# A change to a kernel

A Trainium2 kernel in raw Bass. Each change is traced through the code before it is run; then its result is given, and at the end why.

## The inputs

The reference program's inputs, by name, type and shape:

~~~text
x: float32 [4, 256, 128]
ctx_512: float32 [4, 256, 64]
L0_attn_in_w_cls: float32 [384, 128]
L0_attn_in_b_cls: float32 [384]
L0_attn_out_w_cls: float32 [128, 128]
L0_attn_out_b_cls: float32 [128]
L0_attn_in_w_loc: float32 [384, 128]
L0_attn_in_b_loc: float32 [384]
L0_attn_out_w_loc: float32 [128, 128]
L0_attn_out_b_loc: float32 [128]
L0_xattn_Wk: float32 [128, 128]
L0_xattn_bk: float32 [128]
L0_xattn_Wq: float32 [128, 128]
L0_xattn_bq: float32 [128]
L0_xattn_Wv: float32 [128, 128]
L0_xattn_bv: float32 [128]
L0_xattn_Wck: float32 [64, 128]
L0_xattn_bck: float32 [128]
L0_xattn_Wcq: float32 [128, 128]
L0_xattn_bcq: float32 [128]
L0_xattn_Wcv: float32 [64, 128]
L0_xattn_bcv: float32 [128]
L0_xattn_Wp: float32 [128, 128]
L0_xattn_bp: float32 [128]
L0_ffn_norm_weight: float32 [128]
L0_ffn_router_weight: float32 [16, 128]
L0_ffn_router_bias: float32 [16]
L0_ffn_fc1_weight: float32 [16, 512, 128]
L0_ffn_fc1_bias: float32 [16, 512]
L0_ffn_fc2_weight: float32 [16, 128, 512]
L0_ffn_fc2_bias: float32 [16, 128]
L1_attn_w_ln_z: float32 [128, 128]
L1_attn_b_ln_z: float32 [128]
L1_attn_w_dt: float32 [128, 128]
L1_attn_b_dt: float32 [128]
L1_attn_w_y: float32 [128, 128]
L1_attn_b_y: float32 [128]
L1_attn_w_yact: float32 [128, 128]
L1_attn_b_yact: float32 [128]
L1_attn_h0: float32 [128]
L1_attn_w_fc: float32 [512, 128]
L1_attn_b_fc: float32 [512]
L1_attn_w_fcact: float32 [512, 128]
L1_attn_b_fcact: float32 [512]
L1_attn_w_out: float32 [128, 512]
L1_attn_b_out: float32 [128]
L1_attn_g_sio: float32 [128]
L1_attn_g_ffn: float32 [128]
L1_xattn_Wq: float32 [128, 128]
L1_xattn_bq: float32 [128]
L1_xattn_Wk: float32 [64, 128]
L1_xattn_bk: float32 [128]
L1_xattn_Wv: float32 [64, 128]
L1_xattn_bv: float32 [128]
L1_xattn_Wo: float32 [128, 128]
L1_xattn_bo: float32 [128]
L1_ffn_Wr: float32 [128, 8]
L1_ffn_W1: float32 [8, 128, 192]
L1_ffn_W2: float32 [8, 192, 128]
L1_ffn_W3: float32 [8, 128, 192]
~~~

## The kernel

This version passes the check below. Parts that the changes do not touch are left out, as marked.

~~~python
import concourse.bass as bass
from concourse import mybir
from collections import namedtuple
from contextlib import ExitStack
F32 = mybir.dt.float32
BF16 = mybir.dt.bfloat16
U32 = mybir.dt.uint32
ALU = mybir.AluOpType
ACT = mybir.ActivationFunctionType
AX = mybir.AxisListType
BATCH, SEQ, D = 4, 256, 128
CTX_D = 64
HEADS, HD = 16, 8
WIN = 16
P = 128
TILES = BATCH * SEQ // P
TOK = BATCH * SEQ
QT = SEQ // P
# ... lines 19 to 69 left out
def memory(nc, ctx):
    m = Core()
    m.ctx = ctx
# ... lines 73 to 76 left out
    m.dve_done, m.dve_count = ctx.enter_context(nc.semaphore("dve_done")), [0]
    def sb(name, shape, dt=F32):
        return ctx.enter_context(nc.sbuf_tensor(name, shape, dt))
    m.sb = sb
    m.bank = [ctx.enter_context(nc.psum_tensor(f"bank{i}", [P, 512], F32)) for i in range(8)]
# ... lines 82 to 112 left out
    m.rem = sb("rem", [P, 2 * SEQ])
# ... lines 114 to 125 left out
    m.mv = sb("mv", [P, TILES, 2])
    m.rstd = sb("rstd", [P, TILES])
    m.veps = sb("veps", [P, TILES])
    m.rms = sb("rms", [P, TILES])
# ... lines 130 to 135 left out
def row(m, name):
    return m.rows[:, ROWS.index(name), :]
# ... lines 138 to 149 left out
def chain(engine, sem, count=None):
    count = [0] if count is None else count
    def link(ins):
        count[0] += 1
        ins.then_inc(sem, 1)
        engine.wait_ge(sem, count[0])
    return link
class ClassToken:
    def __init__(self, nc, m, dram, ctx):
        self.nc, self.m, self.dram = nc, m, dram
        def sem(n):
            m.stage_sems.append(nc.alloc_semaphore("pre_" + n))
            return m.stage_sems[-1]
# ... lines 163 to 182 left out
    def sync(self, sp, slot):
# ... lines 184 to 197 left out
        if slot in S_LOADS:
            i = S_LOADS.index(slot)
            if i == 0:
                sp.wait_ge(self.m1_full, self.m1_no["cls", 1] + 1)
# ... lines 202 to 259 left out
    def tensor(self, pe, slot):
        m, t, B = self.m, self.nc.tensor, self.m.bank
# ... lines 262 to 281 left out
        if slot == S_CLS[2]:
            pe.wait_ge(self.halves, len(H128) + len(H64))
            pe.wait_ge(self.m1_read, self.m1_no["cls", 0])
# ... lines 285 to 289 left out
        if slot == S_CLS[3]:
            pe.wait_ge(self.m1_read, self.m1_no["cls", 1])
# ... lines 292 to 296 left out
        if slot == S_CLS[4]:
            pe.wait_ge(self.m1_read, self.m1_no["cls", 2])
# ... lines 299 to 302 left out
    def scalar(self, act, slot):
        m, s, B = self.m, self.nc.scalar, self.m.bank
        link = chain(act, self.achain, self.act_count)
# ... lines 306 to 308 left out
        if slot == S_CLS[0] + 1:
            act.wait_ge(self.s_q, 1)
            link(s.activation(self.q4[:, :], B[3][:, 0:BATCH], ACT.Identity, bias=scol(m, "cls_q"), scale=SCALE))
            for c in range(2):
                act.wait_ge(self.s_k, c + 1)
                s.activation(self.kc[:, 512 * c:512 * c + 512], B[c][:, :], ACT.Identity,
                             bias=col(m, "cls_k")).then_inc(self.s_ke, 1)
        if slot == S_CLS[1] + 5:
            act.wait_ge(self.s_nm, 1)
            for b in range(BATCH):
                link(s.activation(self.pc[:, b, :], B[3 + b // 2][0:HEADS, (b % 2) * SEQ:(b % 2 + 1) * SEQ], ACT.Exp,
                                  bias=self.negm[:, b:b + 1], accum_out=self.den[:, b:b + 1]))
            s.copy(self.rd[:, :], self.den[:, :]).then_inc(self.s_ex, 1)
    def vector(self, dve, slot):
        m, v, B = self.m, self.nc.vector, self.m.bank
        link = chain(dve, m.dve_done, m.dve_count)
        if slot == 0:
            for side, value in ((0, 0.0), (1, BF16_ONES)):
                v.memset(m.stack_sides[:, :, side, :], value).then_inc(self.rest, 1)
# ... lines 328 to 330 left out
        if slot == S_CLS[0] + 1:
# ... lines 332 to 335 left out
            v.tensor_tensor(self.qblk[:, :, :], self.hmask[:, :].unsqueeze(1).broadcast_to([P, BATCH, HEADS]),
                            self.q4[:, :].unsqueeze(2).broadcast_to([P, BATCH, HEADS]), ALU.mult).then_inc(self.s_qe, 1)
            dve.wait_ge(self.in_rows, 16)
            for c in range(2):
                dve.wait_ge(self.s_v, 4 * c + 4)
                v.tensor_tensor(self.vc[:, 4 * c:4 * c + 4, :], B[2 + 3 * c][:, :].rearrange("p (t e) -> p t e", e=D),
                                row(m, "cls_v").unsqueeze(1).broadcast_to([P, 4, D]), ALU.add).then_inc(self.s_ve, 1)
# ... lines 343 to 351 left out
        if slot == S_CLS[1] + 6:
            dve.wait_ge(self.s_ex, 1)
            link(v.reciprocal(self.negm[:, :], self.rd[:, :]))
            v.tensor_tensor(self.pc[:, :, :], self.pc[:, :, :], self.negm[:, :].unsqueeze(2).broadcast_to([HEADS, BATCH, SEQ]),
                            ALU.mult).then_inc(self.s_pn, 1)
        if slot == S_CLS[2] + 1:
            dve.wait_ge(self.m1_full, self.m1_no["cls", 0] + 1)
            v.tensor_copy(self.pcT[:, :, :], B[7][:, 0:TILES * HEADS].rearrange("p (t h) -> p t h", h=HEADS)).then_inc(self.m1_read, 1)
        if slot == S_CLS[3] + 1:
            dve.wait_ge(self.m1_full, self.m1_no["cls", 1] + 1)
            v.tensor_tensor(self.cx[:, :, :], B[7][:, 0:BATCH * HEADS].rearrange("p (b h) -> p b h", h=HEADS),
                            self.hmask[:, :].unsqueeze(1).broadcast_to([P, BATCH, HEADS]), ALU.mult).then_inc(self.m1_read, 1)
            dve.wait_ge(self.m1_read, self.m1_no["cls", 1] + 1)
            v.tensor_reduce(self.cc[:, :], self.cx[:, :, :], AX.X, ALU.add).then_inc(self.s_cxe, 1)
        if slot == S_CLS[4] + 1:
            dve.wait_ge(self.m1_full, self.m1_no["cls", 2] + 1)
            v.tensor_tensor(m.cls_z[:, :, :], B[7][0:1, :].rearrange("p (b d) -> p b d", d=D),
                            m.x[0][0:1, 0:TILES:QT, :], ALU.add).then_inc(self.m1_read, 1)
            dve.wait_ge(self.m1_read, self.m1_no["cls", 2] + 1)
            link(v.tensor_tensor(m.cls_z[:, :, :], m.cls_z[:, :, :],
                                 row(m, "cls_o")[0:1].unsqueeze(1).broadcast_to([1, BATCH, D]), ALU.add))
S_QK, S_QKE, S_HIGH, S_SPLIT = 0, 1, 2, 3
S_SHIFT, S_V, S_VE = 34, 7, 8
S_MAX, S_HEAD = 16, 38
S_EV = 57
Chain = namedtuple("Chain", "ott yt out norm x1t")
OTT, YT, OUT, NORM, X1T = range(5)
NEAR, FAR, LAST = Chain(59, 61, 63, 66, 67), Chain(60, 62, 65, 69, 71), Chain(60, 62, 64, 67, 68)
S_FIRST = 4
# ... lines 381 to 387 stand in the diff
F_FIRST = 12
S_CLS = (1, 5, 38, 42, 46)
FC_PARTS = 16
S_PICK = 50
S_LOGITS = tuple(16 * n + (FAR, LAST)[n == BATCH - 1].x1t + 2 for n in range(BATCH))
S_WEIGHTS = 16 + FAR.x1t + 5
# ... lines 394 to 406 stand in the diff
def q_then_k(parts, a, b):
    view = parts[:, :, :, :]
    (row, _), (term, _), (half, _), _ = view.ap
    return bass.AP(view.tensor, view.offset + term * a, [[row, P], [term * (b - a) + half, 2], [1, SEQ]])
def stack_rows(m, n, h, side, rows):
    base = P // 2 * (h // HALF)
    return m.stack[n % 4][base:base + rows, h % HALF, side, :]
def keep_warm(nc, m, bank, times):
    for _ in range(times):
        nc.tensor.matmul(bank[:, :], m.identb[:, :], m.causal_qk[:, 0:4, :], start=True, stop=True)
# ... lines 417 to 420 left out
def scaled_variance(nc, out, var, eps):
    return nc.gpsimd.tensor_scalar(out, var, 1.0 + eps, LN_EPS * eps, ALU.mult, ALU.add)
# ... lines 423 to 430 left out
def attention_pipeline(nc, m, jobs, tag, max_banks, side=None, then=None, cleared=False, fill=16, dve_first=False, tight=False):
    ctx = ExitStack()
    sides = side(ctx) if side else []
    NJ = len(jobs)
    start = [16 * n for n in range(NJ)]
    def lead(n):
        if n == 0:
            return 0
        return -S_FIRST if jobs[n].out_of is not None and jobs[n - 1].out_of is None else PRE
    begin = [start[n] - lead(n) for n in range(NJ)]
    slots = start[-1] + FAR.x1t + 3
    B = m.bank
    NMX, NST = max_banks, 5 - max_banks
# ... lines 444 to 446 left out
    steps = [NEAR if tight and n == 0 else LAST if then and n == NJ - 1 else FAR for n in range(NJ)]
# ... lines 448 to 450 left out
    def kept_by(engine, n, heads=HEADS):
# ... lines 452 to 462 left out
    m1_no = {(s, n): i for i, (_, s, n) in enumerate(m1)}
    with ctx:
        def sem(n):
            m.stage_sems.append(nc.alloc_semaphore(tag + n))
            return m.stage_sems[-1]
        m0_full, m0_read, m1_full, m1_read = sem("m0_full"), sem("m0_read"), sem("m1_full"), sem("m1_read")
        stack = [sem(f"stack{i}") for i in range(4)]
        shift = [sem(f"shift{i}") for i in range(4)]
        high_in, split, v_in = sem("high_in"), sem("split"), sem("v_in")
        max_mm, max_read, scores, exps, pv_done = sem("max_mm"), sem("max_read"), sem("scores"), sem("exps"), sem("pv_done")
        nm_split, nm_rem, nmT_in = sem("nm_split"), sem("nm_rem"), sem("nmT_in")
        ot_in, y_ready, yT_in, x1_ready, x1T_in = sem("ot_in"), sem("y_ready"), sem("yT_in"), sem("x1_ready"), sem("x1T_in")
        res_ready, var_ready, rstd_ready, veps_ready = sem("res_ready"), sem("var_ready"), sem("rstd_ready"), sem("veps_ready")
        ones_in, kept, kept_dve = sem("ones_in"), sem("kept"), sem("kept_dve")
        window, xs_ready = sem("window"), sem("xs_ready")
        for part in sides:
# ... lines 479 to 496 left out
        def late(slot, step, more=0):
# ... lines 498 to 506 left out
        def shift_rows(sp, n):
            sp.wait_ge(nmT_in, n + 1)
            for part in range(2):
                sp.dma_start(m.stack[n % 4][SHIFT_ROW + part:P:P // 2, :, 0, :],
                             m.nmT[n % 2][HEADS * part:HEADS * (part + 1), :]).then_inc(shift[n % 4], 16)
# ... lines 512 to 522 left out
        def _(sp):
# ... lines 524 to 533 left out
            for n in range(max(NJ - 4, 0), NJ):
                sp.wait_ge(shift[n % 4], 32 * (n // 4 + 1))
# ... lines 536 to 538 left out
        def _(pool):
            g = nc.gpsimd
            two = [P, 2, SEQ]
            def splitting(n, step):
# ... lines 543 to 548 left out
                rem = m.rem[:, :].rearrange("p (c t) -> p c t", c=2)
                if step == 0:
                    pool.wait_ge(high_in, n + 1)
                    g.tensor_tensor(parts[:, 4], src, parts[:, 0], ALU.subtract).then_inc(split, 1)
                if step == 1:
                    g.tensor_copy(parts[:, 3:6:2, 0, :], parts[:, 0, 0:1, :].broadcast_to(two)).then_inc(split, 1)
                    g.tensor_copy(parts[:, 1:3, 1, :], parts[:, 0, 1:2, :].broadcast_to(two)).then_inc(split, 1)
# ... lines 556 to 558 left out
                if step == 3:
                    g.tensor_tensor(rem, src, parts[:, 0], ALU.subtract).then_inc(split, 1)
                if step == 4:
                    pool.wait_ge(split, TERMS * n + 5)
                    g.tensor_tensor(q_then_k(parts, 2, 5), rem, parts[:, 4], ALU.subtract).then_inc(split, 1)
# ... lines 564 to 618 left out
        def _(pe):
            t = nc.tensor
            for slot in range(slots):
# ... lines 622 to 653 left out
                if n is not None:
# ... lines 655 to 658 left out
                    for k in range(QT):
                        lo = j.b * SEQ + k * P
# ... lines 661 to 740 left out
                for k in range(QT):
                    n, r = inside(slot, S_PV + k)
                    if n is not None and r % 4 == 0:
# ... lines 744 to 760 left out
                        for a, b in zip(cuts, cuts[1:]):
                            for i in range(4):
                                h = 4 * g + i
                                lo = (g // 2) * SEQ
# ... lines 765 to 773 left out
        def _(act):
            s = nc.scalar
            for slot in range(slots):
# ... lines 777 to 779 left out
                if n is not None:
# ... lines 781 to 785 left out
                    s.activation(m.qk32[n % 2][:, SEQ:2 * SEQ], M0[:, SEQ:2 * SEQ], ACT.Identity,
                                 bias=j.cols[1]).then_inc(m0_read, 1)
# ... lines 788 to 794 left out
                if n is not None:
# ... lines 796 to 799 left out
                    act.wait_ge(m0_read, m0_no["shift", n] + 1)
                    s.sem_inc(nmT_in, 1)
                n = late(slot, YT, 1)
                if n is not None and jobs[n].out:
                    act.wait_ge(m0_full, m0_no["yt", n] + 1)
                    if out_no[n]:
                        prev = outs[out_no[n] - 1]
                        act.wait_ge(m1_full, m1_no["a_out", prev] + 1)
                    s.copy(m.yT[:, :], M0[:, 0:SEQ]).then_inc(m0_read, 1)
                    act.wait_ge(m0_read, m0_no["yt", n] + 1)
                    s.sem_inc(yT_in, 1)
                n = late(slot, X1T, 1)
                if n is not None and n in x1ts:
# ... lines 813 to 816 left out
                    s.sem_inc(x1T_in, 1)
                n = at(slot, S_EV)
                if n is not None:
                    act.wait_ge(pv_done, 4 * n + 4)
# ... lines 821 to 824 left out
                if n is not None:
                    c = 16 * n + h
                    act.wait_ge(scores, c + 1)
                    if c >= 8:
                        act.wait_ge(pv_done, (c - 8) // 4 + 1)
# ... lines 830 to 834 left out
        def _(dve):
            v = nc.vector
            link = chain(dve, m.dve_done, m.dve_count)
            def split_first():
                src, parts = m.qk32[0][:, :].rearrange("p (c t) -> p c t", c=2), m.qkl[0]
                rem = m.rem[:, :].rearrange("p (c t) -> p c t", c=2)
                two = [P, 2, SEQ]
                dve.wait_ge(high_in, 1)
                v.tensor_tensor(parts[:, 4], src, parts[:, 0], ALU.subtract).then_inc(split, 1)
                v.tensor_copy(parts[:, 3:6:2, 0, :], parts[:, 0, 0:1, :].broadcast_to(two)).then_inc(split, 1)
                v.tensor_copy(parts[:, 1:3, 1, :], parts[:, 0, 1:2, :].broadcast_to(two)).then_inc(split, 1)
                dve.wait_ge(split, 1)
                v.tensor_copy(q_then_k(parts, 1, 3), parts[:, 4]).then_inc(split, 1)
                v.tensor_tensor(rem, src, parts[:, 0], ALU.subtract).then_inc(split, 1)
                dve.wait_ge(split, 5)
                v.tensor_tensor(q_then_k(parts, 2, 5), rem, parts[:, 4], ALU.subtract).then_inc(split, 1)
# ... lines 851 to 854 left out
            for slot in range(slots):
# ... lines 856 to 860 left out
                if n is not None:
                    j = jobs[n]
                    dve.wait_ge(m1_full, m1_no["v", n] + 1)
                    if n >= 4:
                        dve.wait_ge(pv_done, 4 * (n - 3))
# ... lines 866 to 871 left out
                    ins.then_inc(m1_read, 1)
                    dve.wait_ge(m1_read, m1_no["v", n] + 1)
                    v.sem_inc(v_in, 1)
# ... lines 875 to 880 left out
                if n is not None:
# ... lines 882 to 896 left out
                    v.sem_inc(y_ready, 1)
                n = late(slot, OUT, 1)
                if n is not None and jobs[n].out:
                    j = jobs[n]
                    o, i = j.out, out_no[n]
                    dve.wait_ge(m1_full, m1_no["a_out", n] + 1)
                    dve.wait_ge(res_ready, i + 1)
                    ts = slice(QT * j.b, QT * j.b + QT)
                    v.tensor_tensor(m.z[:, :, :], M1[:, 0:SEQ].rearrange("p (q d) -> p q d", q=QT),
                                    m.xres[:, ts, :], ALU.add).then_inc(m1_read, 1)
                    dve.wait_ge(m1_read, m1_no["a_out", n] + 1)
# ... lines 908 to 913 left out
                    ins.then_inc(var_ready, 1)
                n = late(slot, NORM)
                if n is not None and jobs[n].out:
                    j = jobs[n]
                    dve.wait_ge(rstd_ready, out_no[n] + 1)
                    dve.wait_ge(var_ready, out_no[n] + 1)
# ... lines 920 to 929 left out
                if n is not None:
# ... lines 931 to 936 left out
                    v.tensor_tensor(parts[:, :, HEADS:2 * HEADS], x[:, :, :], parts[:, :, 0:HEADS],
                                    ALU.subtract).then_inc(nm_split, 1)
                n, r = inside(slot, S_MAX)
# ... lines 940 to 948 left out
            if then:
                then.vector_on(dve)
def layer0_attention(nc, m, dram):
    with ExitStack() as ctx:
        rec = recurrence(nc, m, dram, ctx)
        m.late_hid = rec.hid[1]
        choice = expert_choice(nc, m, dram, ctx, rec)
        jobs = []
        for b in range(BATCH):
            j = Job(LOCAL, b, "local", m.xT[0], m.xT[0], P, (h128(m, "loc_q"), h128(m, "loc_k"), w128(m, "loc_v")),
                    (scol(m, "loc_q"), col(m, "loc_k")), row(m, "loc_v"),
                    out=dict(w=w128(m, "loc_o"), bias="loc_o", x=m.x[0], y=m.x[1], xT=m.xT[1], cls=True, wait=None))
            j.out_of = None
            jobs.append(j)
        for b in range(BATCH):
            j = Job(CAUSAL, b, "self", m.xT[1], m.xT[1], P, (h128(m, "self_q"), h128(m, "self_k"), w128(m, "self_v")),
                    (scol(m, "self_q"), col(m, "self_k")), row(m, "self_v"))
            j.out_of = b + 1
            jobs.append(j)
            j = Job(FULL, b, "cross", m.xT[1], m.ctxT, CTX_D, (h128(m, "cross_q"), h64(m, "cross_k"), w64(m, "cross_v")),
                    (scol(m, "cross_q"), col(m, "cross_k")), row(m, "cross_v"), first=True,
                    out=dict(w=w128(m, "self_o"), bias="self_o", x=m.x[1], y=m.x[2], xT=None, cls=False, wait=b + 1))
            j.out_of = b + 1
            jobs.append(j)
        attention_pipeline(nc, m, jobs, "l0_", max_banks=3, side=lambda c: [ClassToken(nc, m, dram, c), choice], then=choice,
                           fill=F_FIRST, tight=True)
def layer1_cross(nc, m, router, last_norm, top2):
    jobs = []
    for b in range(BATCH):
        j = Job(FULL, b, "enc", m.xT[1], m.ctxT, CTX_D, (h128(m, "enc_q"), h64(m, "enc_k"), w64(m, "enc_v")),
                (scol(m, "enc_q"), col(m, "enc_k")), row(m, "enc_v"),
# ... lines 980 to 986 stand in the diff
    sb = lambda n, s, d=F32: ctx.enter_context(nc.sbuf_tensor("moe_" + n, s, d))
    B = m.bank
    a = m.arena
    bf = lambda lo, n: a[:, lo:lo + n].bitcast(BF16)
    onehot = bf(0, 4096).rearrange("p (t s) -> p t s", t=TILES)
    onehotT = bf(4096, 4096).rearrange("p (r t) -> p r t", r=PAIRS)
    fc2 = a[:, 8192:16384].rearrange("p (e f d) -> p e f d", e=E0, f=FT)
    xn = a[:, 16384:17408].rearrange("p (t d) -> p t d", t=TILES)
    xnl = bf(17408, 1536).rearrange("p (l t d) -> p l t d", l=3, t=TILES)
# ... lines 996 to 1037 left out
    xn_ready, xnT_mm, xnT_in, lg_mm, lg_in = [sem(n) for n in ("xn_ready", "xnT_mm", "xnT_in", "lg_mm", "lg_in")]
    lgT_mm, lgT_in, pos_ready, posT_mm, posT_in, pos_out, slotted = [sem(n) for n in (
        "lgT_mm", "lgT_in", "pos_ready", "posT_mm", "posT_in", "pos_out", "slotted")]
    spread = [sem(f"spread{k}") for k in range(PAIRS // 2)]
    pos_rows = nc.dram_tensor("pos_rows", (E0, TOK), BF16).ap()
    xnl_ready, oh_ready, xe_mm, xe_in, gl_ready, gs_mm, gs_in = [sem(n) for n in (
# ... lines 1044 to 1050 stand in the diff
    part.uses = ([(S_NORM_COL, "norm_col", 0)] + [(slot, "xs", k) for k, (slot, _, _) in enumerate(S_TURN)]
                 + [(slot, "routed", k) for k, (slot, _) in enumerate(S_ROUTED)])
    def sync(sp, slot):
        if slot == S_ROUTER:
            sp.wait_ge(padded, 2)
# ... lines 1056 to 1062 left out
    def sync_on(sp):
        sp.wait_ge(part.pv_done, 12 * BATCH)
# ... lines 1065 to 1080 left out
    def gpsimd(pool, slot):
        g = nc.gpsimd
        link = chain(pool, pchain, pool_count)
        if slot == S_ROUTER - 2:
            g.memset(wr[:, :], 0.0).then_inc(padded, 1)
            g.memset(rb[:, :], 0.0).then_inc(padded, 1)
# ... lines 1087 to 1093 left out
        link(g.tensor_scalar(pm64[:, :], pmod[:, :], float(CAP + 1), -float(CAP), ALU.is_ge, ALU.mult))
# ... lines 1095 to 1097 left out
        g.memset(fact[:, :], 0.0).then_inc(const, 1)
        for matrix, quarters in ((before_it, range(1, BATCH)), (of_expert, range(1 - BATCH, BATCH))):
            link(g.memset(matrix[:, :], 0.0))
            for q in quarters:
                link(g.affine_select(out=matrix[:, :], in_=matrix[:, :], compare_op=ALU.not_equal, fill=1.0,
# ... lines 1103 to 1120 stand in the diff
        nc.clear_and_free_semaphores(m.stage_sems)
        m.stage_sems = []
        for k in range(4):
            ts = slice(2 * k, 2 * k + 2)
            pool.wait_ge(var_ready, k + 1)
            link(scaled_variance(nc, m.veps[:, ts], m.mv[:, ts, 1], RMS_EPS))
            g.tensor_tensor(m.rms[:, ts], m.veps[:, ts], m.eps[:, 0:1].broadcast_to([P, 2]), ALU.pow).then_inc(rms_ready, 1)
# ... lines 1128 to 1133 left out
    def routed(bank, sequences, done):
        for b in sequences:
            ins = nc.tensor.matmul(bank[QUARTER * b:QUARTER * (b + 1), 0:SEQ], wr[:, :], xnT[:, b * SEQ:(b + 1) * SEQ], start=True, stop=True)
        ins.then_inc(done, 1)
    def tensor(pe, slot):
        t, M1 = nc.tensor, B[7]
# ... lines 1140 to 1145 stand in the diff
                pe.wait_ge(part.xs_ready, hi // QT)
                turned(M1, lo, hi, part.m1_full)
        for k, (at, sequences) in enumerate(S_ROUTED):
            if slot == at:
                pe.wait_ge(r_in, 16 + 16 * BATCH)
                pe.wait_ge(part.m1_read, part.m1_no["routed", k])
# ... lines 1152 to 1157 stand in the diff
        routed(B[1], (BATCH - 1,), lg_mm)
        pe.wait_ge(lg_in, 1)
        for q in range(QT):
            t.transpose(B[4][:, q * P:(q + 1) * P], logits[:, q * P:(q + 1) * P], m.ident[:, :]).then_inc(lgT_mm, 1)
        pe.wait_ge(drawn, 1)
        keep_warm(nc, m, B[7], F_ROUTE)
        pe.wait_ge(counted, 1)
        pe.wait_ge(const, 5)
        t.matmul(B[2][:, 0:2], before_it[:, :], ranks[:, :, SEQ - 1], start=True, stop=False, skip_group_check=True)
        t.matmul(B[2][:, 1:2], of_expert[:, :], ranks[:, 0, SEQ - 1:SEQ], start=False, stop=True, skip_group_check=True).then_inc(count_mm, 1)
        pe.wait_ge(pos_ready, 1)
# ... lines 1169 to 1175 stand in the diff
                for l in range(3):
                    ins = t.matmul(B[c][:, :], xnl[:, l, i, :], onehot[:, i, 512 * c:512 * c + 512],
                                   start=(i == 0 and l == 0), stop=(i == TILES - 1 and l == 2))
                if i == TILES - 1:
                    ins.then_inc(xe_mm, 1)
        keep_warm(nc, m, B[7], F_EXPERT)
# ... lines 1182 to 1208 left out
        for r in range(PAIRS):
            if r >= 2:
                pe.wait_ge(h_in, r - 1)
            for half in range(2):
                keep_warm(nc, m, B[7], F_EXPERT)
# ... lines 1214 to 1236 left out
    def scalar(act, slot):
        s, M1 = nc.scalar, B[7]
        if slot == S_NORM_COL + 1:
            act.wait_ge(part.m1_full, part.m1_no["norm_col", 0] + 1)
            s.copy(norm_col[:, :], M1[:, 0:1]).then_inc(part.m1_read, 1)
            act.wait_ge(part.m1_read, part.m1_no["norm_col", 0] + 1)
        for k, (at, lo, hi) in enumerate(S_TURN):
            if slot == at + 1:
                act.wait_ge(part.m1_full, part.m1_no["xs", k] + 1)
                weighed_by_norm(M1, lo, hi).then_inc(part.m1_read, 1)
        for k, (at, sequences) in enumerate(S_ROUTED):
            if slot == at + 1:
                act.wait_ge(r_in, 16 + 16 * BATCH)
                act.wait_ge(part.m1_full, part.m1_no["routed", k] + 1)
                with_bias(M1, sequences).then_inc(part.m1_read, 1)
# ... lines 1252 to 1274 left out
    def vector(dve, slot):
        v = nc.vector
        link = chain(dve, m.dve_done, m.dve_count)
        if slot == S_DRAW:
            dve.wait_ge(part.m1_read, part.m1_no["routed", 1] + 1)
# ... lines 1280 to 1285 left out
            if slot == at:
                draw(link, three, pooled[:, 0:CAP], three, i)
    def vector_on(dve):
        v = nc.vector
        link = chain(dve, m.dve_done, m.dve_count)
        for i in range(len(S_MERGE), CAP // 8):
# ... lines 1292 to 1297 stand in the diff
                v.sem_inc(drawn, 1)
        dve.wait_ge(const, 5)
        for b in range(BATCH):
            link(v.tensor_copy(fact[QUARTER * b:QUARTER * b + E0, 0:1], highest[:, CAP - 1:CAP]))
        for k, op in enumerate((ALU.is_gt, ALU.is_equal)):
            link(v.tensor_scalar(compared[:, k, :], logits, fact[:, 0:1], None, op))
        for k in range(2):
            link(v.tensor_tensor_scan(ranks[:, k, :], ones[:, :], compared[:, k, :], 0.0, ALU.mult, ALU.add))
        v.sem_inc(counted, 1)
        dve.wait_ge(count_mm, 1)
        link(v.tensor_copy(fact[:, 1:3], B[2][:, 0:2]))
        for k in range(2):
            link(v.scalar_tensor_tensor(out=placed[:, k, :], in0=ranks[:, k, :], scalar=fact[:, 1 + k:2 + k], in1=compared[:, k, :],
                                        op0=ALU.add, op1=ALU.mult))
        link(v.tensor_scalar(kept, placed[:, 1, :], float(CAP), None, ALU.is_le))
        link(v.tensor_tensor(kept, kept, placed[:, 1, :], ALU.mult))
# ... lines 1314 to 1320 left out
        v.tensor_tensor(by_tile(lgT[:, :, :]), lt, top.unsqueeze(3).broadcast_to([P, BATCH, QT, E0]), ALU.subtract).then_inc(lgT_in, 1)
# ... lines 1322 to 1324 left out
        for i in range(TILES):
            v.tensor_tensor(onehot[:, i, :].rearrange("p (e s) -> p e s", e=E0),
                            iota_s[:, :].unsqueeze(1).broadcast_to([P, E0, CAP]),
                            posT[:, i, :].unsqueeze(2).broadcast_to([P, E0, CAP]), ALU.is_equal).then_inc(oh_ready, 1)
# ... lines 1329 to 1332 left out
        def bias_in(r):
# ... lines 1334 to 1336 left out
            v.tensor_tensor(hid[r % 2][:, :, :, :].rearrange("p o f c -> p (o f) c"),
                            B[r % 2][:, :].rearrange("p (g c) -> p g c", c=CAP),
                            b1[:, 2 * r:2 * r + 2, :].rearrange("p o f -> p (o f)").unsqueeze(2).broadcast_to([P, 2 * FT, CAP]),
                            ALU.add).then_inc(h_in, 1)
        def softmax():
# ... lines 1342 to 1344 left out
            link(v.tensor_tensor(gate[:, :, :], gate[:, :, :], inv[:, :].unsqueeze(2).broadcast_to([P, TILES, E0]), ALU.mult))
# ... lines 1346 to 1353 left out
        def gate_terms():
# ... lines 1355 to 1357 left out
            v.tensor_tensor(gl[:, :, 2, :], grem[:, :, :], gl[:, :, 1, :], ALU.subtract).then_inc(gl_ready, 1)
# ... lines 1359 to 1371 left out
        def y_terms(c):
            rs = slice(4 * c, 4 * c + 4)
            rem = m.x[1][:, rs, :]
# ... lines 1375 to 1377 left out
            v.tensor_tensor(ygl[:, 2, rs], rem, ygl[:, 1, rs], ALU.subtract).then_inc(ygl_ready, 1)
# ... lines 1379 to 1400 left out
        def spread_of(k):
# ... lines 1402 to 1406 left out
            ins.then_inc(var_ready, 1)
        def norm_out(k):
            dve.wait_ge(var_ready, k + 1)
# ... lines 1410 to 1423 left out
    part.sync, part.gpsimd, part.tensor, part.scalar, part.vector = sync, gpsimd, tensor, scalar, vector
    part.sync_on, part.gpsimd_on, part.tensor_on, part.scalar_on, part.vector_on = sync_on, gpsimd_on, tensor_on, scalar_on, vector_on
    return part
def recurrence(nc, m, dram, ctx):
    part = Core()
    sem = lambda n: m.ctx.enter_context(nc.semaphore("rec_" + n))
    sb = lambda n, s, d=F32: ctx.enter_context(nc.sbuf_tensor("rec_" + n, s, d))
    B = m.bank
    a = m.arena
    x3, xr = m.x[0], m.x[2]
    xnT, xn = m.xT[0], m.x[1]
# ... lines 1435 to 1443 left out
    ffn_mm, s_in, hid_in, out_mm, var_ready, rstd_ready, zf = [sem(n) for n in (
# ... lines 1445 to 1447 left out
    part.xn_ready, part.hid = xn_ready, hid
# ... lines 1449 to 1454 left out
    def gpsimd_on(pool):
        g = nc.gpsimd
        def power(c, done, count):
            g.tensor_tensor(m.rstd[:, tiles(c)], m.veps[:, tiles(c)], m.eps[:, 0:1].broadcast_to([P, 4]), ALU.pow).then_inc(done, 1)
            pool.wait_ge(done, count)
        def rows_back():
# ... lines 1461 to 1465 left out
            for c in range(2):
                pool.wait_ge(xn_ready, c + 1)
                g.tensor_tensor(x3[:, tiles(c), :], xn[:, tiles(c), :], m.rstd[:, tiles(c)].unsqueeze(2).broadcast_to([P, 4, D]),
                                ALU.mult).then_inc(scaled_in, 1)
# ... lines 1470 to 1541 left out
    def scalar_on(act):
        s = nc.scalar
        def turned(c, g, count):
            act.wait_ge(tr_mm, count)
            s.activation(xnT[:, cols(c)], B[c][:, :], ACT.Copy, scale=col(m, g)).then_inc(tr_in, 1)
        def silu(u):
# ... lines 1548 to 1550 left out
            s.activation(sil[u % 2], B[3 + 2 * (u % 3)][:, :], ACT.Silu, bias=col(m, f"act{u % FT}")).then_inc(s_in, 1)
# ... lines 1552 to 1556 left out
        for c in range(2):
# ... lines 1558 to 1561 left out
            s.activation(zg[:, cols(c)], B[3 + 3 * c][:, :], ACT.Sigmoid, bias=col(m, "lnz")).then_inc(p_in, 1)
            act.wait_ge(p_mm, 3 * c + 3)
            s.activation(sg[:, cols(c)], B[4 + 3 * c][:, :], ACT.Sigmoid, bias=col(m, "yact")).then_inc(sg_in, 1)
# ... lines 1565 to 1574 left out
    def vector_on(dve):
        v = nc.vector
        link = chain(dve, m.dve_done, m.dve_count)
        def by_tile(t):
            return t.rearrange("p (t d) -> p t d", d=D)
        def squares(x, c):
            link(v.tensor_tensor(sq[c], x[:, tiles(c), :], x[:, tiles(c), :], ALU.mult))
            link(v.tensor_reduce(m.veps[:, tiles(c)], sq[c], AX.X, ALU.add))
            v.tensor_scalar(m.veps[:, tiles(c)], m.veps[:, tiles(c)], 1.0 / D, RMS_EPS, ALU.mult, ALU.add).then_inc(ms_ready, 1)
        def scaled(x, c, count):
            dve.wait_ge(rs_ready, count)
            v.tensor_tensor(xn[:, tiles(c), :], x[:, tiles(c), :], m.rstd[:, tiles(c)].unsqueeze(2).broadcast_to([P, 4, D]),
                            ALU.mult).then_inc(xn_ready, 1)
        def scans(c):
            dve.wait_ge(p_in, c + 1)
            link(v.tensor_tensor(fg[:, cols(c)], fg[:, cols(c)], zg[:, cols(c)], ALU.mult))
            for b in range(2 * c, 2 * c + 2):
                sl = slice(b * SEQ, (b + 1) * SEQ)
                v.tensor_tensor_scan(h[:, sl], og[:, sl], fg[:, sl], col(m, "h0"), ALU.mult, ALU.add).then_inc(h_ready, 1)
# ... lines 1594 to 1597 left out
        def gated(c):
            dve.wait_ge(y_mm, c + 1)
            v.scalar_tensor_tensor(out=yT[:, cols(c)], in0=B[c][:, :], scalar=col(m, "wy"), in1=sg[:, cols(c)],
                                   op0=ALU.add, op1=ALU.mult).then_inc(y_in, 1)
# ... lines 1602 to 1609 left out
        def hidden(u):
            c, f = divmod(u, FT)
            dve.wait_ge(s_in, u + 1)
            v.scalar_tensor_tensor(out=hid[c][:, f, :], in0=B[2 + 2 * (u % 3)][:, :],
                                   scalar=col(m, f"fc{f}"), in1=sil[u % 2], op0=ALU.add, op1=ALU.mult).then_inc(hid_in, 1)
        def spread_first():
            dve.wait_ge(out_mm, 1)
            link(v.tensor_tensor(xr[:, tiles(0), :], xr[:, tiles(0), :], by_tile(B[0][:, :]), ALU.add))
            for i in range(4):
                link(v.bn_stats(m.stats[:, i, :], xr[:, i, :]))
            for i in range(4):
                ins = v.bn_aggr(m.mv[:, i, :], m.stats[:, i, :])
            link(ins)
            v.tensor_scalar(m.veps[:, tiles(0)], m.mv[:, tiles(0), 1], LN_EPS, None, ALU.add).then_inc(var_ready, 1)
        def norm_first():
            dve.wait_ge(rstd_ready, 1)
            for i in range(4):
                link(v.tensor_scalar(m.x[1][:, i, :], xr[:, i, :], m.mv[:, i, 0:1], m.rstd[:, i:i + 1], ALU.subtract, ALU.mult))
            v.sem_inc(zf, 1)
# ... lines 1629 to 1633 left out
        for c in range(2):
            added(c)
            squares(xr, c)
        for c in range(2):
            scaled(xr, c, c + 1)
# ... lines 1639 to 1650 left out
    part.sync_on, part.gpsimd_on, part.tensor_on, part.scalar_on, part.vector_on = sync_on, gpsimd_on, tensor_on, scalar_on, vector_on
    return part
class LastNorm:
    def __init__(self, nc, m, hid):
        self.nc, self.m, self.hid = nc, m, hid
        self.table = m.sb("late_table", [P, 1])
        sem = lambda n: m.ctx.enter_context(nc.semaphore("late_" + n))
        self.uses = [(S_NORMED, "normed", 0)]
        self.var_ready, self.rstd_ready, self.z_ready, self.out_mm, self.exp_in = [sem(n) for n in (
            "var_ready", "rstd_ready", "z_ready", "out_mm", "exp_in")]
    def sync(self, sp, slot):
        pass
    def gpsimd(self, pool, slot):
        m = self.m
# ... lines 1665 to 1672 stand in the diff
        m = self.m
        if slot == S_PRODUCT:
            for i in range(4):
                for f in range(FT):
                    ins = self.nc.tensor.matmul(m.bank[1][:, i * D:(i + 1) * D], self.hid[:, f, i * P:(i + 1) * P],
                                                m.w_out[:, f, :], start=(f == 0), stop=(f == FT - 1))
            ins.then_inc(self.out_mm, 1)
        if slot == S_NORMED:
            pe.wait_ge(self.m1_read, self.m1_no["normed", 0])
            pe.wait_ge(self.z_ready, 1)
            for i in range(4):
                ins = self.nc.tensor.transpose(m.bank[7][:, i * P:(i + 1) * P], m.x[1][:, 4 + i, :], m.ident[:, :])
            ins.then_inc(self.m1_full, 1)
        if slot == S_NEEDED:
            pe.wait_ge(self.m1_read, self.m1_no["normed", 0] + 1)
    def scalar(self, act, slot):
# ... lines 1689 to 1694 stand in the diff
    def vector(self, dve, slot):
        m, v = self.m, self.nc.vector
        link = chain(dve, m.dve_done, m.dve_count)
        xr, second = m.x[2], slice(4, TILES)
        if slot == S_SUMMED:
            dve.wait_ge(self.out_mm, 1)
            link(v.tensor_tensor(xr[:, second, :], xr[:, second, :], m.bank[1][:, :].rearrange("p (t d) -> p t d", d=D), ALU.add))
            for i in range(4, TILES):
                link(v.bn_stats(m.stats[:, i, :], xr[:, i, :]))
            for i in range(4, TILES):
# ... lines 1705 to 1715 stand in the diff
        sem = lambda n: m.ctx.enter_context(nc.semaphore("top_" + n))
        sb = lambda n, s, d=F32: ctx.enter_context(nc.sbuf_tensor("top_" + n, s, d))
        self.uses = [(slot, "lg", n) for n, slot in enumerate(S_LOGITS)] + [(S_COMB, "comb", 0)]
        self.combT = m.fcw[0:E1, 3 * HT * P:3 * HT * P + TOK]
        self.rows = nc.dram_tensor("comb_rows", (2, E1, 512), F32).ap()
# ... lines 1721 to 1745 left out
    def gaps(self, link, c):
        v, ts = self.nc.vector, slice(4 * c, 4 * c + 4)
        link(v.tensor_copy(self.idxf[:, ts, :], self.idx[:, ts, 0:2]))
        v.tensor_tensor(self.w[:, ts, :], self.top[:, ts, 0:2], self.top[:, ts, 0:1].broadcast_to([P, 4, 2]),
                        ALU.subtract).then_inc(self.dif, 1)
# ... lines 1751 to 1754 left out
    def weights(self, dve, link, c):
# ... lines 1756 to 1760 left out
        link(v.tensor_tensor(w, w, den.unsqueeze(2).broadcast_to([P, 4, 2]), ALU.mult))
# ... lines 1762 to 1776 left out
    def spread_out(self, sp, c):
# ... lines 1778 to 1781 left out
        for k in range(HT // 3):
            for e, f, lo, hi in ((2 * k, 3 * k, 0, P), (2 * k, 3 * k + 1, 0, F1 - P), (2 * k + 1, 3 * k + 1, F1 - P, P),
                                 (2 * k + 1, 3 * k + 2, 0, P)):
                sp.dma_start(self.weighing[c][lo:hi, f, :], self.rows[c, e:e + 1, :].to_broadcast([hi - lo, 512])).then_inc(self.spread[c][k], 16)
# ... lines 1786 to 1799 left out
    def tensor(self, pe, slot):
        M1 = self.m.bank[7]
        if slot in S_LOGITS:
            n = S_LOGITS.index(slot)
            pe.wait_ge(self.m1_read, self.m1_no["lg", n])
# ... lines 1805 to 1807 left out
        if slot == S_COMB:
            pe.wait_ge(self.m1_read, self.m1_no["comb", 0])
            self.turn(pe, M1, 0).then_inc(self.m1_full, 1)
    def scalar(self, act, slot):
        if slot == S_WEIGHTS + 1:
            self.exponentials(act, 0)
        if slot == S_COMB + 1:
            act.wait_ge(self.m1_full, self.m1_no["comb", 0] + 1)
            self.turned(self.m.bank[7], 0).then_inc(self.m1_read, 1)
            act.wait_ge(self.m1_read, self.m1_no["comb", 0] + 1)
            self.nc.scalar.sem_inc(self.cT_in, 1)
    def vector(self, dve, slot):
        m, v = self.m, self.nc.vector
        link = chain(dve, m.dve_done, m.dve_count)
        for n, first in enumerate(S_LOGITS):
            if slot == first + 1:
                dve.wait_ge(self.m1_full, self.m1_no["lg", n] + 1)
                v.tensor_copy(self.lg[:, QT * n:QT * n + QT, :], m.bank[7][:, 0:QT * E1].rearrange("p (t e) -> p t e", e=E1)).then_inc(self.m1_read, 1)
                dve.wait_ge(self.m1_read, self.m1_no["lg", n] + 1)
# ... lines 1827 to 1837 left out
class Top2:
    def __init__(self, nc, m, out, router):
        self.nc, self.m, self.out, self.router = nc, m, out, router
        sem = lambda n: m.ctx.enter_context(nc.semaphore("top_" + n))
        B, a = m.bank, m.arena
# ... lines 1843 to 1851 left out
        self.var_ready, self.rstd_ready, self.stored, self.done = sem("var_ready"), sem("rstd_ready"), sem("stored"), sem("done")
    def hidden(self, pe, u):
        m, t, B = self.m, self.nc.tensor, self.m.bank
# ... lines 1855 to 1890 left out
    def gated(self, dve, u):
# ... lines 1892 to 1894 left out
        v.tensor_tensor(self.sil[u % 2], self.m.bank[2 * (u % 2) + 1][:, :], self.sil[u % 2], ALU.mult).then_inc(self.gs_in, 1)
# ... lines 1896 to 1906 left out
        if slot in S_UNITS:
# ... lines 1908 to 1921 left out
        for k, (lo, hi) in enumerate(self.parts):
# ... lines 1923 to 1927 left out
        for k, (lo, hi) in enumerate(self.parts):
# ... lines 1929 to 1947 left out
    def vector_on(self, dve):
        m, v = self.m, self.nc.vector
        link = chain(dve, m.dve_done, m.dve_count)
        def spread_of(k):
            lo, hi = self.parts[k]
# ... lines 1953 to 1962 left out
        def norm_out(k):
            lo, hi = self.parts[k]
# ... lines 1965 to 1982 left out
def build(nc, dram, out):
    with ExitStack() as ctx:
# ... lines 1985 to 1987 left out
        router = Router(nc, m, last, ctx)
# ... lines 1989 to 2049 left out
~~~

## The check

Each version is built for the chip and then run in the instruction-level simulator with its race detector on. The run must end, and the outputs must be finite and agree with the reference within bounds. A version can fail by a data race, a semaphore race, a deadlock, NaN or inf, wrong values, a read of memory that it has not written, or a refusal by the build. The simulator fills memory that was never written with NaN and refuses most reads of bytes that still belong to an earlier tile. The race detector takes semaphore waits and drains, with what follows from them, as order. Queue order serves between TensorE's matmuls and transposes, except in the row-tile case below; on another engine it does not order a compute instruction's write after an earlier compute instruction's read, whatever the distance. It also counts as data races, when nothing orders them, two engines on one PSUM bank and 32-partition quadrant, reads included; two matmuls from different row tiles of one tiling mode into one bank and quadrant; and two Pool instructions in which different Q7 cores both read or both write the same 16 partitions, the cores being counted from each operand's start partition. A wait on an engine's compute instruction covers its earlier compute instructions. Most reads of SBUF or PSUM bytes last written under another tensor's name are refused, padding included.

## Change 1, to the kernel above

~~~diff
--- before.py
+++ after.py
@@ -381,7 +381,7 @@
 F_STACK, F_FILL, F_SHIFT, F_OTT, F_YT = 3, 2, 3, 1, 2
 PRE = 7
 S_STACK = [(3, (0,)), (5, (4, 1, 3)), (8, (2, 5))]
-F_EXPERT = 1
+F_EXPERT = 0
 F_GATED = 8
 S_PV = 43
 S_PARTS = (3, 3, 4, 5, 6, 7)
@@ -394,13 +394,15 @@
 S_COMB = 98
 U_TURN = 10
 S_UNITS = range(105, 122, 2)
-S_PRODUCT, S_SUMMED, S_POWER, S_NORM, S_NORMED, S_NEEDED = 1, 4, 6, 9, 14, 32 - PRE
+S_PRODUCT, S_SUMMED, S_POWER, S_NORM, S_NORMED, S_NEEDED = 1, 4, 6, 12, 21, 32 - PRE
+F_SECOND = 8
 S_LOADS = list(range(96, 96 + 2 * (FC_PARTS + 3), 2))
 F_ROUTE = 18
 QUARTER = P // BATCH
 EARLY = QUARTER * (BATCH - 1)
 S_ROUTER, S_NORM_COL, S_OPEN = 140, 186, 226
 S_TURN, S_ROUTED = ((196, 0, 4), (216, 4, 6)), ((199, (0, 1)), (219, (2,)))
+S_WARM, F_LAST = {238: 5, 240: 1}, 14
 S_DRAW, S_GATHER, S_MERGE = 222, 230, (238, 238, 239, 242, 242)
 def stack_rest(nc, m, sem, side):
     nc.gpsimd.memset(m.stack_sides[:, :, side, :], (0.0, BF16_ONES)[side]).then_inc(sem, 1)
@@ -980,7 +982,8 @@
                 out=dict(w=w128(m, "enc_o"), bias="enc_o", x=m.x[1], y=m.x[2], xT=m.xT[0], cls=False, wait=None))
         j.out_of = None
         jobs.append(j)
-    attention_pipeline(nc, m, jobs, "l1_", max_banks=2, cleared=True, side=lambda ctx: [router, last_norm, top2], then=top2, dve_first=True)
+    attention_pipeline(nc, m, jobs, "l1_", max_banks=2, cleared=True, side=lambda ctx: [router, last_norm, top2], then=top2, fill=F_SECOND,
+                       dve_first=True)
 def expert_choice(nc, m, dram, ctx, rec):
     part = Core()
     sem = lambda n: m.ctx.enter_context(nc.semaphore("moe_" + n))
@@ -1044,7 +1047,7 @@
         "xnl_ready", "oh_ready", "xe_mm", "xe_in", "gl_ready", "gs_mm", "gs_in")]
     h_mm, h_in, h_act, y_mm, ygl_ready, out_mm = [sem(n) for n in (
         "h_mm", "h_in", "h_act", "y_mm", "ygl_ready", "out_mm")]
-    padded, counted, count_mm, drawn = sem("padded"), sem("counted"), sem("count_mm"), sem("drawn")
+    padded, counted, count_mm, drawn, gathered = [sem(n) for n in ("padded", "counted", "count_mm", "drawn", "gathered")]
     var_ready, rms_ready, ex_in, rounds, turning = sem("var_ready"), sem("rms_ready"), sem("ex_in"), sem("rounds"), sem("turning")
     x2, x3 = m.x[2], m.x[0]
     out_rows = lambda i: (B[2], B[3], B[6], B[7])[i // 2][:, (i % 2) * D:(i % 2 + 1) * D]
@@ -1103,18 +1106,25 @@
                                      base=QUARTER * q, pattern=[[-1, P]], channel_multiplier=1))
         g.sem_inc(const, 1)
         pool.wait_ge(const, 5)
+        pool.wait_ge(part.pv_done, 11 * BATCH)
+        pool.wait_ge(part.m1_read, part.m1_no["routed", 1] + 1)
+        row_terms(link, 0, TILES - QT).then_inc(xnl_ready, 1)
+        pool.wait_ge(xnl_ready, 1)
+    def row_terms(link, lo, hi):
+        g, rem = nc.gpsimd, m.x[1][:, lo:hi, :]
+        link(g.tensor_tensor(xn[:, lo:hi], rem, row(m, "moe_norm").unsqueeze(1).broadcast_to([P, hi - lo, D]), ALU.mult))
+        link(g.tensor_copy(xnl[:, 0, lo:hi], xn[:, lo:hi]))
+        link(g.tensor_tensor(rem, xn[:, lo:hi], xnl[:, 0, lo:hi], ALU.subtract))
+        link(g.tensor_copy(xnl[:, 1, lo:hi], rem))
+        return g.tensor_tensor(xnl[:, 2, lo:hi], rem, xnl[:, 1, lo:hi], ALU.subtract)
     def gpsimd_on(pool):
         g = nc.gpsimd
         link = chain(pool, pchain, pool_count)
         pool.wait_ge(part.xs_ready, BATCH)
-        pool.wait_ge(part.pv_done, 9 * BATCH)
-        link(g.tensor_tensor(xn, m.x[1][:, :, :], row(m, "moe_norm").unsqueeze(1).broadcast_to([P, TILES, D]), ALU.mult))
         pool.wait_ge(xnT_mm, 1)
-        link(g.tensor_copy(xnl[:, 0], xn))
-        link(g.tensor_tensor(m.x[1][:, :, :], xn, xnl[:, 0], ALU.subtract))
-        link(g.tensor_copy(xnl[:, 1], m.x[1][:, :, :]))
-        g.tensor_tensor(xnl[:, 2], m.x[1][:, :, :], xnl[:, 1], ALU.subtract).then_inc(xnl_ready, 1)
-        pool.wait_ge(xnl_ready, 1)
+        pool.wait_ge(gathered, 1)
+        row_terms(link, TILES - QT, TILES).then_inc(xnl_ready, 1)
+        pool.wait_ge(xnl_ready, 2)
         pool.wait_ge(lg_in, 1)
         pool.wait_ge(part.x1_ready, 2 * BATCH)
         pool.wait_ge(fc2_in, 16)
@@ -1140,6 +1150,8 @@
         if slot == S_NORM_COL:
             pe.wait_ge(part.m1_read, part.m1_no["norm_col", 0])
             t.transpose(M1[:, 0:P], row(m, "moe_norm"), m.ident[:, :]).then_inc(part.m1_full, 1)
+        if slot in S_WARM:
+            keep_warm(nc, m, B[0], S_WARM[slot])
         for k, (at, lo, hi) in enumerate(S_TURN):
             if slot == at:
                 pe.wait_ge(part.m1_read, part.m1_no["xs", k])
@@ -1152,6 +1164,7 @@
                 routed(M1, sequences, part.m1_full)
     def tensor_on(pe):
         t = nc.tensor
+        keep_warm(nc, m, B[0], F_LAST)
         pe.wait_ge(part.xs_ready, BATCH)
         turned(B[3], TILES - QT, TILES, xnT_mm)
         pe.wait_ge(xnT_in, 1)
@@ -1169,7 +1182,7 @@
         for q in range(QT):
             t.transpose(B[5][:, q * P // 2:(q + 1) * P // 2].bitcast(BF16), posb[:, q * P:(q + 1) * P],
                         m.identb[:, :]).then_inc(posT_mm, 1)
-        pe.wait_ge(xnl_ready, 1)
+        pe.wait_ge(xnl_ready, 2)
         for i in range(TILES):
             pe.wait_ge(oh_ready, i + 1)
             for c in range(2):
@@ -1292,6 +1305,7 @@
             draw(link, three, pooled[:, 0:CAP], three, i)
         dve.wait_ge(lg_in, 1)
         link(v.tensor_copy(pooled[:, CAP:CAP + SEQ], logits[EARLY:EARLY + E0, :]))
+        v.sem_inc(gathered, 1)
         for i in range(CAP // 8):
             draw(link, pooled, highest, pooled, i)
             if i == CAP // 16 - 1:
@@ -1665,8 +1679,13 @@
         if slot == S_POWER:
             pool.wait_ge(self.var_ready, 1)
             self.nc.gpsimd.tensor_tensor(m.rstd[:, 4:TILES], m.veps[:, 4:TILES], m.eps[:, 0:1].broadcast_to([P, 4]),
-                                         ALU.pow).then_inc(self.rstd_ready, 1)
+                                                                                      ALU.pow).then_inc(self.rstd_ready, 1)
             pool.wait_ge(self.rstd_ready, 1)
+            shift = m.rms[:, 4:TILES]
+            self.nc.gpsimd.tensor_tensor(shift, m.mv[:, 4:TILES, 0], m.rstd[:, 4:TILES], ALU.mult).then_inc(self.rstd_ready, 1)
+            pool.wait_ge(self.rstd_ready, 2)
+            self.nc.gpsimd.tensor_scalar(shift, shift, -1.0, None, ALU.mult).then_inc(self.rstd_ready, 1)
+            pool.wait_ge(self.rstd_ready, 3)
         if slot == S_NEEDED:
             pool.wait_ge(self.z_ready, 1)
     def tensor(self, pe, slot):
@@ -1689,6 +1708,12 @@
         m = self.m
         if slot == S_SUMMED:
             self.nc.scalar.activation(self.table[:, :], m.eps[:, 0:1], ACT.Exp).then_inc(self.exp_in, 1)
+        if slot == S_NORM:
+            act.wait_ge(self.rstd_ready, 3)
+            for i in range(4, TILES):
+                ins = self.nc.scalar.activation(m.x[1][:, i, :], m.x[2][:, i, :], ACT.Identity, bias=m.rms[:, i:i + 1],
+                                                scale=m.rstd[:, i:i + 1])
+            ins.then_inc(self.z_ready, 1)
         if slot == S_NORMED + 1:
             act.wait_ge(self.m1_full, self.m1_no["normed", 0] + 1)
             self.nc.scalar.copy(m.xT[1][:, 512:TOK], m.bank[7][:, :]).then_inc(self.m1_read, 1)
@@ -1705,11 +1730,6 @@
                 ins = v.bn_aggr(m.mv[:, i, :], m.stats[:, i, :])
             link(ins)
             v.tensor_scalar(m.veps[:, second], m.mv[:, second, 1], LN_EPS, None, ALU.add).then_inc(self.var_ready, 1)
-        if slot == S_NORM:
-            dve.wait_ge(self.rstd_ready, 1)
-            for i in range(4, TILES):
-                link(v.tensor_scalar(m.x[1][:, i, :], xr[:, i, :], m.mv[:, i, 0:1], m.rstd[:, i:i + 1], ALU.subtract, ALU.mult))
-            v.sem_inc(self.z_ready, 1)
 class Router:
     def __init__(self, nc, m, out, ctx):
         self.nc, self.m, self.out = nc, m, out
~~~

### Trace

1. The diff, in order.
 - `F_EXPERT` 1 to 0.
 - `S_NORM` 9 to 12 and `S_NORMED` 14 to 21; new `F_SECOND`, `S_WARM`, `F_LAST`.
 - Layer 1 passes `fill=F_SECOND`.
 - New semaphore `gathered`.
 - Pool, in the staged part: waits on `pv_done` and `m1_read`, then `row_terms` on tiles 0 to 5 (`xn`, `xnl`, `m.x[1]`).
 - `gpsimd_on`: `row_terms` on tiles 6 and 7; the `pv_done` wait for 36 goes.
 - PE: `keep_warm` on `B[0]` at slots 238 and 240 and at the head of `tensor_on`; `xnl_ready` wait 1 becomes 2.
 - DVE: `v.sem_inc(gathered, 1)`.
 - `LastNorm`: Pool builds -mean*rstd in `m.rms[:, 4:8]`; ACT instead of DVE writes `m.x[1]` tiles 4 to 7 and raises `z_ready`.

2. `F_EXPERT = 0`. `keep_warm` is `for _ in range(times)` around a matmul without a semaphore, so zero trips leave every count unchanged. `fill=8` goes into left-out lines; nothing printed shows it carrying a count.

3. Constants. `S_NEEDED` is 32 - 7 = 25. `S_NORMED` 21 has its ACT copy at slot 22, still ahead of 25, where PE waits `m1_no["normed", 0] + 1`. `self.uses = [(S_NORMED, "normed", 0)]` moves with the constant, so its place in the M1 order follows it. Could the move reorder M1 so that PE waits on a later read? Every listed use takes its number from its slot, and ACT or DVE reads one slot after PE writes. Job 0's out and the logits come at slots 63 and 73. This closes unless the left-out list holds another use at 21, which is not visible.

4. `LastNorm` on Pool, slot 6. It waits `var_ready` 1. On DVE that increment follows `link(ins)` after the last `bn_aggr`, so `mv` tiles 4 to 7 are complete. The power writes `rstd` and raises `rstd_ready` to 1, then a wait; the multiply into `shift` raises it to 2, then a wait; the in-place negation raises it to 3, then a wait. Each dependent Pool operation has its completion wait, and every operand starts at partition 0 in SBUF, legal for Pool.

5. Is `m.rms[:, 4:8]` still being read by its former user? The printed use is in the expert stage, whose result feeds the recurrence and then `xr`. The new write sits behind `var_ready` from DVE, and a wait on an engine's compute instruction covers its earlier compute instructions, so a DVE reader is closed. A reader on another engine would be upstream of the data that reaches `out_mm`. The exact reader is left out.

6. ACT at slot 12 waits `rstd_ready` 3, then four Identity activations, tile i taking `bias=m.rms[:, i:i+1]` and `scale=m.rstd[:, i:i+1]`. The Trainium skill gives ACTIVATE as func(scale * in + bias) with [128,1] pointers, so x*rstd - mean*rstd is the same normalization. `m.x[2]` tiles 4 to 7 were written by DVE before `var_ready`, reached through Pool. The last activation alone raises `z_ready`; a wait on it covers the three before it.

7. Write after read on `m.x[1]` tiles 4 to 7, now from ACT. Earlier readers: Pool in the recurrence (`xn = m.x[1]`), covered by Pool's `rstd_ready`; PE transposes, ahead of `out_mm`, which DVE waits on before `var_ready`; DVE itself, covered by `var_ready`. Apart from its `link` chain on `dve_done`, the removed DVE block had only the `rstd_ready` wait and the `z_ready` increment, and both have successors. Consumers are PE at slot 21 (`z_ready` 1) and Pool at slot 25.

8. A cycle? PE slot 1, DVE slot 4, Pool slot 6, ACT slot 12, PE slot 21, ACT slot 22. Every edge goes to a later slot, so none closes.

9. Pool's early `row_terms`. `pv_done` reaches 48 = 12 * 4 over twelve jobs; the wait is for 44, job 10 done. Job 10 starts at 160 and its PV runs from about 203 to 219. `routed` 1 is issued at 219 and read by ACT at 220. `S_OPEN` is 226, presumably this part's slot, though its guard is left out. Neither wait asks for job 11's later work, so Pool does not hold what it waits for.

10. Does PE still transpose `m.x[1]` tiles 0 to 5 when Pool overwrites them? `S_TURN` handles 0 to 3 at slot 196 and 4 to 5 at 216, waiting `xs_ready` 2 and 3. `routed(M1, (2,))` at 219 comes later on PE, and ACT's read raises `m1_read` to `m1_no["routed", 1] + 1`. That wait therefore covers both transposes and the producers of tiles 0 to 5. Job 11 concerns batch 3, tiles 6 and 7, which `lo, hi = 0, 6` excludes.

11. Inside `row_terms`: scaled copy into `xn`, bf16 copy to term 0, remainder into `m.x[1]`, copy to term 1, last term. The first four are linked, each a wait on `pchain`; the fifth raises `xnl_ready` to 1, which Pool awaits. Shapes: `xn[:, 0:6]` is [128, 6, 128], as are the row broadcast and `xnl[:, 0, 0:6]`.

12. `xn` and `xnl` lie in the arena at words 16384 to 18944. Do they overlap buffers of job 11? The former `xn` write was allowed after 36, job 8, while `xnl` waited for the end. The new wait of 44 covers every buffer whose last user is job 8, 9 or 10, which fits four rotating stacks up to the third, or the even pair. The layout is left out, so this is not fully settled; the stronger threshold points to a boundary that was worked out.

13. `gpsimd_on`, second part: `xs_ready` 4, `xnT_mm` 1 (PE has transposed tiles 6 and 7 from `m.x[1]`), `gathered` 1, then `row_terms(6, 8)` raising `xnl_ready` to 2. PE waits 2 before reading `xnl`, so all tiles are in. The one printed waiter for 1 is Pool itself, in order before the second increment. `pv_done` 36 is subsumed by the 44 already waited on.

14. Could `gathered` deadlock? DVE raises it after `lg_in`, which needs PE's last `routed(B[1], ...)`, which needs `xnT_in`. None of these waits on `xnl_ready`. Pool's own `lg_in` wait comes later. The linked copy before `v.sem_inc` has already completed.

15. `keep_warm` on `B[0]` at 238 (5 matmuls), 240 (1) and in `tensor_on` (14). Is another engine reading the bank? `NMX` is 3 and `NST` 2, which suggests `B[0]` is a max bank. Job 11's maxima run around slot 192 to 208; their DVE reads feed the exponentials, which PE must await before job 11's PV, ending near 235. So PE's stream at 238 is ordered after those reads. The assignment itself is left out. `B[0]` is next used for `xe`, with `start=True` at i = 0, l = 0, on PE. Each output is 512 fp32, one bank; `identb` and `causal_qk` are read later by existing calls too.

16. Weighing. Every new wait has a matching increment and every moved producer an ordering path. The riskiest access is Pool's early overwrite of `m.x[1]` tiles 0 to 5 with the arena write; `pool.wait_ge(part.m1_read, part.m1_no["routed", 1] + 1)` closes the first and the wait for 44 plausibly the second. The forecast is a pass, with a race in the unseen arena layout or bank assignment as the remaining doubt.

Verdict before the run: it passes the check (chance of passing: 77 in 100).

### Result

The version failed with a data race.

~~~text
PsumBankConflict: PSUM bank conflict (core 0): PE WRITE(bank1) and the earlier DVE READ(bank1) both use PSUM bank 1, partitions 0-31, and nothing orders them: the earlier instruction is DVE instruction #637 and engine PE is only synchronized with DVE instructions through #636.
Prior Instruction I-7574 : DVE TensorTensor wait:S[late_out_mm]>=1 out=[dt.float32@x2_set+512:[[1024, 128], [1, 512]]] in=[dt.float32@x2_set+512:[[1024, 128], [1, 512]], dt.float32@bank1_set:[[512, 128], [1, 512]]] op=AluOpType.add  update:S[dve_done]++1
Current Instruction I-6253 :  PE Matmult out=[dt.float32@bank1_set:[[512, 128], [1, 256]]] in=[dt.bfloat16@arena_set+1280:[[40960, 62], [1, 256]], dt.bfloat16@arena_set+1024:[[40960, 62], [1, 128]]] start_tensor_calc=True stop_tensor_calc=False tile_size=(64, 128) tile_position=(0, 0) 
~~~

## Trying a fix

The prior instruction is the DVE add of `LastNorm.vector` at slot 4, reading `m.bank[1]` after `late_out_mm`. The current one is a layer 1 PE matmul on 62 arena partitions into bank 1, likely a maximum product of job 0, whose phase starts at `S_MAX`, 16. PE knows DVE only through #636; the add is #637. Before the change PE waited `z_ready` at slot 14, after the add. Moving `S_NORMED` from 14 to 21 puts that wait behind the bank's reuse. The new ACT producer still carries the DVE order through Pool, but too late. PE needs an order after the add before slot 14. `var_ready` follows the add on DVE, so waiting for it at `S_NORM`, 12, supplies this and keeps the transposes at 21.

~~~diff
--- before.py
+++ after.py
@@ -1697,4 +1697,6 @@
                                                 m.w_out[:, f, :], start=(f == 0), stop=(f == FT - 1))
             ins.then_inc(self.out_mm, 1)
+        if slot == S_NORM:
+            pe.wait_ge(self.var_ready, 1)
         if slot == S_NORMED:
             pe.wait_ge(self.m1_read, self.m1_no["normed", 0])
~~~

The wait at slot 12 orders every later PE write to bank 1 after the DVE add. DVE raises `var_ready` at slot 4, needing no PE work later than the product from slot 1, so no cycle arises, and no count changes. The old wait at 14 also covered DVE's slot 9 work, which this one does not; a left-out access between 14 and 21 could have relied on that. A later fault hidden by this stop also remains possible, but a pass is likelier. Chance of passing: 85 in 100.

The patched version passed the check.

The run confirms that the wait at slot 12 ends the race and that no second fault follows in the simulator; the patched version was not run on a chip. It cures the fault and keeps the transposes at 21, but PE can be held from slot 12 on instead of only from the bank's reuse. "PE needs an order after the add before slot 14" is too strict: before that reuse is enough, likely slot 16 or later, a guess at left-out lines. No other printed place needs mending.

## Why change 1 failed

The deciding rule is that two engines on one bank and quadrant need an order. The message states it, and the Trainium skill's PSUM page agrees: TensorE writing against a VectorE read raises `PSUM_COLLISION` with wrong data. Before the change these lines were protected by `pe.wait_ge(self.z_ready, 1)`, met by PE at slot 14, ahead of the reuse of bank 1 that the message names. Nothing in the failing program prevents that overlap on a chip, or PE overwriting the product first; how often it would happen is not run.

The trace in hindsight. Step 3 went wrong. It tested the move of `S_NORMED` only against the order of M1 uses and `S_NEEDED`, and never against what else the PE wait at slot 14 protected. Step 7 repeated the gap: "both have successors" is true of `z_ready`, but its consumer on PE now stands seven slots later. Step 8 looked only for cycles.

The printed code showed `m.bank[1]` read at `S_SUMMED` = 4, `S_MAX, S_HEAD = 16, 38`, and 14 < 16 < 21. The lines in which PE issues the maximum products and picks their bank are left out, so that the matmul in the message is one of them stays an inference. Layer 1 has `max_banks=2`; step 15 already guessed that `B[0]` is a max bank in layer 0, yet bank 1 in layer 1 was not visited.

Step 3 also has a wrong number: layer 1 does not pass `tight`, so job 0 uses `FAR`, whose `out` is 65, not 63; 73 for the logits stands. Step 16's "every moved producer an ordering path" is not enough for a pass: DVE's read of bank 1 is no moved producer, yet it lost its order before a PE write. Its remaining doubt was the arena and, from step 15, the assignment of `B[0]`; the patched version keeps those lines and passes.

To carry over. When a change moves a wait to a later slot, list every instruction of that engine between the old and the new slot, and check whether one of them relied on the wait for its order after another engine's access to the same memory, which for PSUM means the same bank and quadrant.
